# A change to a kernel

A Trainium2 kernel in raw Bass. Each change is traced through the code before it is run; then its result is given, and at the end why.

## The inputs

The reference program's inputs, by name, type and shape:

~~~text
L0_attn_u: float32 [2, 4096, 512]
L0_attn_in_proj_w: float32 [2320, 512]
L0_attn_conv_w: float32 [1280, 4]
L0_attn_conv_b: float32 [1280]
L0_attn_dt_bias: float32 [16]
L0_attn_A_log: float32 [16]
L0_attn_D: float32 [16]
L0_attn_norm_w: float32 [1024]
L0_attn_out_proj_w: float32 [512, 1024]
L0_ffn_fast_b: float32 [16, 16]
L0_ffn_w_fc: float32 [2048, 512]
L0_ffn_w_proj: float32 [512, 2048]
L0_ffn_u: float32 [2048, 16]
L0_ffn_v: float32 [16, 512]
L0_ffn_gate: float32 []
~~~

## The kernel

This version passes the check below. Parts that the changes do not touch are left out, as marked.

~~~python
from contextlib import ExitStack
import concourse.bass as bass
from concourse import mybir
P = 128
F32 = mybir.dt.float32
F32R = mybir.dt.float32r
ALU = mybir.AluOpType
ACT = mybir.ActivationFunctionType
BATCH = 2
SEQ = 4096
DM = 512
KD = DM // P
HEADS = 16
HD = 64
DI = HEADS * HD
NST = 128
TAPS = 4
HIST = TAPS - 1
MX = (DI + 2 * NST) // P
PAIRS = MX // 2
# ... lines 21 to 23 left out
RANK = 16
TOK = 256
CH = TOK // P
# ... lines 27 to 30 left out
NQ = HEADS // QUAD
W_ZX = 2 * DI + 2 * NST
W_ALL = W_ZX + HEADS
Z0, X0, DT0 = 0, DI, W_ZX
G2 = DI // 512
# ... lines 36 to 38 left out
        self.sem, self.per_unit = sem, per_unit
class Unit:
    def __init__(self, it, b):
        self.it, self.b = it, b
        self.n = it * 2 + b
    def back(self, k):
        return Unit(self.it - k // 2, self.b) if k % 2 == 0 else Unit(
            self.it - (k - self.b + 1) // 2, 1 - self.b)
    def ahead(self, k):
        return Unit(self.it + (self.b + k) // 2, (self.b + k) % 2)
    def exists(self):
        return not isinstance(self.n, int) or 0 <= self.n < UNITS
def wait(eng, signal, unit, k):
    value = unit.n * signal.per_unit + k
    if isinstance(value, int) and value <= 0:
        return
    eng.wait_ge(signal.sem, value)
# ... lines 56 to 63 left out
def mm3(pe, out, parts_l, parts_r, first=True, last=True):
    n = len(parts_l[0])
    combos = [(0, 0), (0, 1), (1, 0)]
    ins = None
    for k in range(n):
        for j, (a, b) in enumerate(combos):
            ins = pe.matmul(out, parts_l[a][k], parts_r[b][k],
                            start=first and k == 0 and j == 0, stop=last and k == n - 1 and j == 2)
    return ins
def inverse_root(pool, out, mean_square, eps_t, power_t, unit, added, ready):
    pool.tensor_tensor(out, mean_square, eps_t, ALU.add).then_inc(added.sem, 1)
    wait(pool, added, unit, 1)
    pool.tensor_tensor(out, out, power_t, ALU.pow).then_inc(ready.sem, 1)
def phase1(nc, x, w_in, conv_w, conv_b, dt_bias, a_log, d_skip, ident_d, tri_d, yg):
    with ExitStack() as ctx:
        def sb(name, shape, dt=F32):
            return ctx.enter_context(nc.sbuf_tensor(name, shape, dt))
# ... lines 81 to 84 left out
        def sig(name, per_unit):
            return Signal(sem(name), per_unit)
        w_hi = sb("w_hi", [P, KD, W_ALL], F32R)
        w_lo = sb("w_lo", [P, KD, W_ALL], F32R)
        x_in = sb("x_in", [P, 2, CH, DM])
# ... lines 90 to 92 left out
        raw = sb("raw", [P, 2, MX, TOK + HIST])
        acc = sb("acc", [P, MX, TOK])
        bcT = sb("bcT", [P, 2, 2, TOK])
# ... lines 96 to 105 left out
        ident = sb("ident", [P, P])
        tri = sb("tri", [P, P])
        ones = sb("ones", [P, P])
        sel = sb("sel", [48, HEADS], F32R)
        acsT = sb("acsT", [48, 2, TOK], F32R)
        st = sb("st", [P, 2, CH, 6])
        mv = sb("mv", [P, 2, CH, 2])
        rstd = sb("rstd", [P, 2, CH])
        eps_t = sb("eps_t", [P, CH])
        pace = sb("pace", [P, 1])
        power_t = sb("power_t", [P, CH])
        v = sb("v", [P, 2, CH, HEADS])
        nabs = sb("nabs", [P, 2, CH, HEADS])
        ex = sb("ex", [P, 2, CH, HEADS])
        ln1p = sb("ln1p", [P, 2, CH, HEADS])
        dt = sb("dt", [P, 2, CH, HEADS])
        a = sb("a", [P, 2, CH, HEADS])
# ... lines 123 to 129 stand in the diff
        ps_t = ps("ps_t")
        ps_x = [ps(f"ps_x{i}") for i in range(2)]
        ps_b = [ps(f"ps_b{i}") for i in range(2)]
# ... lines 133 to 135 left out
        c_load = sem("c_load")
        w_hi_done = sem("w_hi_done")
        w_lo_done = sem("w_lo_done")
        setup = sem("setup")
# ... lines 140 to 143 left out
        with nc.Block() as block:
            @block.sync
            def _(sp):
                for k in range(KD):
                    if k >= 2:
                        sp.wait_ge(w_lo_done, k - 1)
                    sp.dma_start(stage(k), w_in[k * P:(k + 1) * P, :]).then_inc(w_load[k % 2], 16)
# ... lines 151 to 157 stand in the diff
                             allow_slow_non_contiguous=True).then_inc(c_load, 16)
            @block.scalar
            def _(act):
# ... lines 161 to 163 left out
                act.wait_ge(c_load, 16 * 7)
                act.activation(neg_a[:, 0, :], neg_a[:, 0, :], ACT.Exp).then_inc(setup_act, 1)
            @block.vector
            def _(dve):
                dve.memset(state[:, :, :], 0.0).then_inc(setup, 1)
                dve.memset(raw[:, :, :, 0:HIST], 0.0).then_inc(setup, 1)
                dve.memset(ones[:, :], 1.0).then_inc(setup, 1)
                dve.memset(acsT[:, :, :].bitcast(F32), 0.0).then_inc(setup, 1)
# ... lines 172 to 178 stand in the diff
                                      ALU.subtract).then_inc(w_lo_done, 1)
                dve.wait_ge(c_load, 16 * 7)
                dve.tensor_copy(sel[0:HEADS, :], ident[0:HEADS, 0:HEADS]).then_inc(setup, 1)
                dve.tensor_copy(sel[32:32 + HEADS, :], ident[32:32 + HEADS, 32:32 + HEADS]).then_inc(setup, 1)
                dve.wait_ge(setup_act, 1)
                dve.tensor_scalar(neg_a[:, 0, :], neg_a[:, 0, :], -1.0, None, ALU.mult).then_inc(setup, 1)
        x_loaded = [sig(f"x_loaded{b}", 8) for b in range(2)]
        ln_step = sig("ln_step", 4)
        rstd_eps = sig("rstd_eps", 1)
        rstd_ready = sig("rstd_ready", 1)
        xn_ready = sig("xn_ready", 2)
        xnT_ps = sig("xnT_ps", 2)
# ... lines 191 to 196 stand in the diff
        dt_ln = sig("dt_ln", 1)
        dt_ready = sig("dt_ready", 1)
        a_ready = sig("a_ready", 1)
        cum_ps = sig("cum_ps", 1)
        cum_step = sig("cum_step", 4)
        cum_ready = sig("cum_ready", 1)
# ... lines 203 to 209 stand in the diff
        x_tok_ready = sig("x_tok_ready", PAIRS)
        z_ps = sig("z_ps", CH * G2)
        zs_ready = sig("zs_ready", CH * G2)
# ... lines 213 to 215 left out
        seg_ready = sig("seg_ready", CH * NQ)
        e_ready = sig("e_ready", CH * NQ)
        s_ready = sig("s_ready", CH * NQ)
        off_ps = sig("off_ps", CH * G2)
        y_off = sig("y_off", CH * G2)
        st_ps = sig("st_ps", CH * G2)
        st_decayed = sig("st_decayed", CH)
        st_added = sig("st_added", CH * G2)
        intra_ps = sig("intra_ps", CH * NQ)
        y_intra = sig("y_intra", CH * G2)
        xdt_ready = sig("xdt_ready", CH)
        xdd_ready = sig("xdd_ready", CH)
        xd_ready = sig("xd_ready", CH)
        y_skip = sig("y_skip", CH)
        y_ready = sig("y_ready", CH)
# ... lines 231 to 240 stand in the diff
            @block.sync
            def _(sp):
                def load(u):
                    if u.exists():
                        wait(sp, xn_ready, u.back(2), CH)
                        sp.dma_start(x_in[:, u.b, :, :], x_v[u.b, u.it]).then_inc(x_loaded[u.b].sem, 16)
                def step(u):
                    load(u.ahead(2))
                    for c in range(CH):
                        wait(sp, y_ready, u, c + 1)
                        sp.dma_start(yg_v[u.b, u.it, c], y[:, c, :]).then_inc(y_stored[c].sem, 16)
                for n in range(2):
                    load(Unit(0, 0).ahead(n))
                over_units(sp, step)
                for c in range(CH):
                    sp.wait_ge(y_stored[c].sem, 16 * UNITS)
            @block.gpsimd
            def _(pool):
                def ln_root(u):
                    if u.exists():
                        wait(pool, ln_step, u, 4)
                        wait(pool, xn_ready, u.back(2), CH)
                        inverse_root(pool, rstd[:, u.b, :], mv[:, u.b, :, 1], eps_t[:, :],
# ... lines 264 to 269 stand in the diff
                        pool.tensor_tensor(
                            xd[:, :].rearrange("p (h d) -> p h d", d=HD),
# ... lines 272 to 278 stand in the diff
            @block.tensor
            def _(pe):
                def x_free(u, use):
                    j = X_ORDER.index(use) - 2
                    w = u if j >= 0 else u.back(1)
                    kind, i = X_ORDER[j % NX]
                    wait(pe, X_FREED[kind], w, i + 1)
                def transpose_xn(u):
                    if not u.exists():
                        return
# ... lines 289 to 295 stand in the diff
                            ins = pe.transpose(ps_t[:, k * P:(k + 1) * P], xn[:, c, k * P:(k + 1) * P],
                                               ident[:, :])
                        ins.then_inc(xnT_ps.sem, 1)
                def xn_parts(c0, n):
                    return [[t[:, k, c0:c0 + n] for k in range(KD)] for t in (xnT_hi, xnT_lo)]
                def w_parts(c0, n):
                    return [[t[:, k, c0:c0 + n] for k in range(KD)] for t in (w_hi, w_lo)]
# ... lines 303 to 312 stand in the diff
                    for m in (2 * i, 2 * i + 1):
                        ins = mm3(pe, bank[:, (m % 2) * TOK:(m % 2 + 1) * TOK],
                                  w_parts(X0 + m * P, P), xn_parts(0, TOK))
                    ins.then_inc(x_ps.sem, 1)
                def cumulate(u):
                    x_free(u, ("cum", 0))
                    wait(pe, a_ready, u, 1)
                    bank = x_bank(u, ("cum", 0))
                    a_u = a[:, u.b, :, :].rearrange("p c h -> p (c h)")
                    pe.matmul(bank[:, 0:CH * HEADS], tri[:, :], a_u, start=True, stop=True)
                    pe.matmul(bank[:, 32:32 + CH * HEADS], ones[:, :], a_u, start=True, stop=True)
                    for c in range(CH):
                        ins = pe.matmul(bank[0:HEADS, (c + 1) * P:(c + 2) * P], a[:, u.b, c, :], tri[:, :],
                                        start=True, stop=True)
                    ins.then_inc(cum_ps.sem, 1)
                def project_z(u, i):
                    x_free(u, ("z", i))
                    c, g = divmod(i, G2)
# ... lines 331 to 350 stand in the diff
                    return ps_y[(c * 5 + i) % 2]
                def c_dot_b(u, c):
                    if c == 0:
                        wait(pe, xc_ready, u, PAIRS)
                    wait(pe, st_added, u, G2 * c - 1)
                    s = slice(c * P, (c + 1) * P)
# ... lines 357 to 365 stand in the diff
                                        acsT[:, u.b, c * P:(c + 1) * P], start=True, stop=True)
                    ins.then_inc(bc_ps.sem, 1)
                def off_diagonal(u, c, g):
                    wait(pe, st_added, u.back(1 + 1), 2 * G2) if c == 0 else None
                    wait(pe, st_added, u, G2 * c)
                    if g == 1:
                        wait(pe, cbm_ready, u, c + 1)
                    pe.matmul(y_bank(c, 1 + g)[:, :], bcT[:, u.b, 1, c * P:(c + 1) * P],
                              state[:, u.b, g * 512:(g + 1) * 512], start=True, stop=True
                              ).then_inc(off_ps.sem, 1)
                def new_state(u, c, g):
                    wait(pe, y_off, u, G2 * c + g + 1)
                    wait(pe, xdd_ready, u, c + 1)
                    if c == 0 and g == 0:
                        wait(pe, x_tok_ready, u, PAIRS)
                    pe.matmul(y_bank(c, 3 + g)[:, :], b_tok[:, u.b, c, :], xdd[:, g * 512:(g + 1) * 512],
                              start=True, stop=True).then_inc(st_ps.sem, 1)
                def intra(u, c, q):
                    if q % 2 == 0:
                        wait(pe, y_intra, u, G2 * c + q // 2)
# ... lines 386 to 390 left out
                        o = (hh % 8) * HD
                        ins = pe.matmul(ps_i[:, o:o + HD], e_buf[:, q % 2, h, :],
                                        xdt[:, hh * HD:(hh + 1) * HD], start=True, stop=True)
# ... lines 394 to 401 stand in the diff
                    intra(u, c, 0)
                    broadcast(u, c, 2)
                    intra(u, c, 1)
                    new_state(u, c, 0)
                    broadcast(u, c, 3)
# ... lines 407 to 409 left out
                    intra(u, c, 3)
                def step(u):
                    n = u.ahead(1)
# ... lines 413 to 448 stand in the diff
            def _(act):
                def xn_high(u):
                    if not u.exists():
# ... lines 452 to 458 stand in the diff
                def softplus(u):
                    wait(act, dt_nabs, u, 1)
                    act.activation(ex[:, u.b], nabs[:, u.b], ACT.Exp).then_inc(dt_ex.sem, 1)
                    wait(act, dt_ex, u, 1)
                    act.activation(ln1p[:, u.b], ex[:, u.b], ACT.Ln, bias=1.0).then_inc(dt_ln.sem, 1)
                def exp_cum(u):
                    wait(act, cum_ready, u, 1)
                    act.activation(ecum[:, u.b], cum[:, u.b], ACT.Exp).then_inc(ecum_ready.sem, 1)
                def raw_copy(u, i):
                    wait(act, x_ps, u, i + 1)
                    wait(act, hist_done, u.back(2), 1)
# ... lines 470 to 477 stand in the diff
                def x_tok_copy(u, i):
# ... lines 479 to 489 stand in the diff
                    wait(act, z_ps, u, i + 1)
                    wait(act, y_ready, u.back(2), CH)
# ... lines 492 to 497 stand in the diff
                        ins = act.activation(e_buf[:, q % 2, h, :], ps_b[q % 2][:, h * P:(h + 1) * P],
                                             ACT.Relu, bias=cum[:, u.b, 0, c, q * QUAD + h:q * QUAD + h + 1],
                                             scale=-1.0)
                    ins.then_inc(seg_ready.sem, 1)
                    wait(act, seg_ready, u, c * NQ + q + 1)
                    act.activation(e_buf[:, q % 2], e_buf[:, q % 2], ACT.Exp, scale=-1.0
                                   ).then_inc(e_ready.sem, 1)
# ... lines 505 to 550 stand in the diff
                def heads(t):
# ... lines 552 to 568 stand in the diff
                        dve.tensor_scalar(xn[:, c, :], x_in[:, b, c, :], mv[:, b, c, 0:1],
                                          rstd[:, b, c:c + 1], ALU.subtract, ALU.mult
                                          ).then_inc(xn_ready.sem, 1)
                def xn_low(u):
                    if not u.exists():
                        return
                    for c in range(CH):
                        wait(dve, hi_ready, u, c + 1)
                        dve.tensor_tensor(xnT_lo[:, :, c * P:(c + 1) * P],
# ... lines 578 to 589 stand in the diff
                def dt_second(u):
                    b = u.b
                    wait(dve, dt_ln, u, 1)
                    dve.scalar_tensor_tensor(dt[:, b], v[:, b], 0.0, ln1p[:, b], ALU.max, ALU.add
                                             ).then_inc(dt_ready.sem, 1)
                    wait(dve, dt_ready, u, 1)
                    dve.tensor_tensor(a[:, b], dt[:, b], neg_a[:, :, :].to_broadcast([P, CH, HEADS]),
                                      ALU.mult).then_inc(a_ready.sem, 1)
                def cum_copy(u):
                    b = u.b
                    bank = x_bank(u, ("cum", 0))
                    acs = bank[:, 0:CH * HEADS].rearrange("p (c h) -> p c h", c=CH)
                    tot = bank[:, 32:32 + CH * HEADS].rearrange("p (c h) -> p c h", c=CH)
                    accT = bank[0:HEADS, P:P + TOK]
                    wait(dve, cum_ps, u, 1)
                    dve.tensor_copy(cum[:, b, 0], acs).then_inc(cum_step.sem, 1)
                    dve.tensor_copy(acsT[0:HEADS, b, :], accT).then_inc(cum_step.sem, 1)
                    dve.tensor_copy(cum[:, b, 2], tot).then_inc(cum_step.sem, 1)
                    wait(dve, cum_step, u, 1)
                    dve.tensor_tensor(cum[:, b, 1], tot, cum[:, b, 0], ALU.subtract
                                      ).then_inc(cum_step.sem, 1)
                    wait(dve, cum_step, u, 2)
                    dve.tensor_tensor(acsT[32:32 + HEADS, b, :], accT, acsT[0:HEADS, b, :].bitcast(F32),
# ... lines 613 to 639 stand in the diff
                    b = u.b
                    wait(dve, cb_ps, u, c + 1)
                    wait(dve, intra_ps, u, c * NQ)
                    wait(dve, st_ps, u, G2 * c)
                    dve.tensor_tensor(cbm[:, c, :], ps_y[(c * 5) % 2][:, 0:P], tri[:, :], ALU.mult
                                      ).then_inc(cbm_ready.sem, 1)
                    if c == 0:
                        wait(dve, x_tok_ready, u, PAIRS)
                        wait(dve, ecum_ready, u, 1)
                    dve.tensor_tensor(heads(xdt[:, :]), heads(x_tok[:, b, c, :]), per_head(dt[:, b, c, :]),
                                      ALU.mult).then_inc(xdt_ready.sem, 1)
                    wait(dve, xdt_ready, u, c + 1)
                    dve.tensor_tensor(heads(xdd[:, :]), heads(xdt[:, :]), per_head(ecum[:, b, 1, c, :]),
                                      ALU.mult).then_inc(xdd_ready.sem, 1)
# ... lines 654 to 660 left out
                def from_state(u, c, g):
                    wait(dve, off_ps, u, G2 * c + g + 1)
# ... lines 663 to 669 left out
                def decay_state(u, c):
                    wait(dve, off_ps, u, G2 * c + 2)
                    wait(dve, st_added, u, G2 * c)
# ... lines 673 to 675 left out
                def add_state(u, c, g):
                    wait(dve, st_ps, u, G2 * c + g + 1)
# ... lines 678 to 681 left out
                def add_intra(u, c, g):
                    wait(dve, intra_ps, u, c * NQ + 2 * g + 2)
                    wait(dve, y_off, u, G2 * c + g + 1)
                    s = y[:, c, g * 512:(g + 1) * 512]
                    dve.tensor_tensor(s, ps_i[:, :], s, ALU.add).then_inc(y_intra.sem, 1)
                def finish(u, c):
                    wait(dve, xd_ready, u, c + 1)
                    wait(dve, y_intra, u, G2 * c + 2)
                    dve.tensor_tensor(y[:, c, :], y[:, c, :], xd[:, :], ALU.add).then_inc(y_skip.sem, 1)
                    wait(dve, y_skip, u, c + 1)
                    if c == 0:
                        wait(dve, zs_ready, u, CH * G2)
                    dve.tensor_tensor(y[:, c, :], y[:, c, :], zs[:, u.b, c, :], ALU.mult
# ... lines 695 to 710 left out
                    add_intra(u, c, 1)
                    finish(u, c)
# ... lines 713 to 755 stand in the diff
def phase2(nc, x, yg, norm_w, w_out, w_fc, w_proj, u_t, v_lr, fast_bt, gate, ident_d, out):
    with ExitStack() as ctx:
        def sb(name, shape, dt=F32):
            return ctx.enter_context(nc.sbuf_tensor(name, shape, dt))
        def sem(name):
            return ctx.enter_context(nc.semaphore(name))
        def sig(name, per_unit):
            return Signal(sem(name), per_unit)
# ... lines 764 to 772 left out
        yT_hi = sb("yT_hi", [P, MI, TOK], F32R)
# ... lines 774 to 784 left out
        ident = sb("ident2", [P, P])
# ... lines 786 to 790 left out
        st = sb("st2", [P, 2, CH, 6])
        mv = sb("mv2", [P, 2, CH, 2])
# ... lines 793 to 797 left out
        pace = sb("pace2", [P, 1])
        power_t = sb("power2_t", [P, CH])
        rms = sb("rms", [P, 2, CH])
        banks = [ctx.enter_context(nc.psum_tensor(f"q{i}", [P, 512], F32)) for i in range(8)]
        ps_t, ps_u, ps_o, ps_d = banks[0:2], banks[2:4], banks[4:6], banks[6:8]
# ... lines 803 to 832 left out
        with nc.Block() as block:
            @block.sync
            def _(sp):
                sp.dma_start(ident[:, :], ident_d).then_inc(const_in, 16)
                sp.dma_start(gate_b[:, :], gate.partition_broadcast(P)).then_inc(const_in, 16)
                sp.dma_start(vr[:, :], v_lr).then_inc(const_in, 16)
                sp.dma_start(fbt[:, :], fast_bt).then_inc(const_in, 16)
                sp.dma_start(nw[:, :], norm_w.rearrange("(m p) -> p m", p=P),
                             allow_slow_non_contiguous=True).then_inc(const_in, 16)
                for h in range(2):
                    sp.dma_start(u_half[h], u_t[:, h * 1024:(h + 1) * 1024]).then_inc(lr_in, 16)
                for n in range(16):
                    if n >= 2:
                        before = n - 2
                        done = before // 8 * 4 + before % 4 + 1
                        sp.wait_ge(abs_done if before // 4 % 2 == 0 else tern_done, done)
                    if n < 8:
                        sp.dma_start(piece(n), fc_v[n % 4]).then_inc(piece_in[n % 2], 16)
# ... lines 851 to 853 left out
                sp.wait_ge(tern_done, 8)
                sp.dma_start(wo_raw, wo_v).then_inc(wo_in, 16)
# ... lines 856 to 901 left out
            def _(dve):
# ... lines 903 to 907 left out
                def ternary(i, w, src, thresholds):
                    loads = 4 * (i // 4) + 2 + i % 4 // 2 + 1
                    dve.wait_ge(piece_in[i % 2], 16 * loads)
                    dve.tensor_tensor(w, src, thresholds, ALU.is_gt).then_inc(tern_step, 1)
# ... lines 912 to 914 left out
                    dve.tensor_tensor(w, w.bitcast(F32), src, ALU.subtract).then_inc(tern_done, 1)
# ... lines 916 to 922 left out
                for j in range(4):
                    dve.tensor_scalar(half[:, j * 512:(j + 1) * 512], banks[j][:, :], 0.5 / DM, 0.5e-5,
                                      ALU.mult, ALU.max).then_inc(half_done, 1)
# ... lines 926 to 928 left out
                for j in range(4):
                    dve.wait_ge(col_ps, j + 1)
                    dve.tensor_scalar(sfc[:, 4 * j:4 * j + 4],
                                      banks[4 + j][:, :].rearrange("p (i t) -> p i t", i=4)[:, :, 0],
                                      2.0, None, ALU.mult).then_inc(col_read, 1)
# ... lines 934 to 936 left out
                for h in range(2):
# ... lines 938 to 941 left out
                    dve.scalar_tensor_tensor(u_half[h], u_half[h], gate_b[0:RANK, 0:1], rec,
                                             ALU.mult, ALU.mult).then_inc(lr_step, 1)
                    dve.wait_ge(lr_step, n + 2)
                    dve.tensor_scalar(u_half[h], u_half[h], 0.5, None, ALU.mult).then_inc(lr_step, 1)
# ... lines 946 to 959 left out
                dve.tensor_scalar(so[:, :], so[:, :], 2.0, None, ALU.mult).then_inc(half_done, 1)
# ... lines 961 to 977 left out
        ln_step = sig("ln2_step", 4)
# ... lines 979 to 983 left out
        xT_ps = sig("x2T_ps", CH)
# ... lines 985 to 1000 left out
        with nc.Block() as block:
            @block.sync
            def _(sp):
                def load(u):
                    if not u.exists():
                        return
                    wait(sp, yT_ps, u.back(2), 4)
                    wait(sp, rms_step, u.back(2), 4)
                    sp.dma_start(y_in[:, u.b], y_v[u.it, u.b]).then_inc(y_loaded[u.b].sem, 16)
                    wait(sp, out_ready, u.back(2), CH)
                    sp.dma_start(x1[:, u.b], x_v[u.it, u.b]).then_inc(xr_loaded[u.b].sem, 16)
                def step(u):
                    for c in range(CH):
                        wait(sp, out_ready, u, c + 1)
                        sp.dma_start(out_v[u.it, u.b, c], o_buf[:, c, :]).then_inc(stored[c].sem, 16)
# ... lines 1016 to 1019 left out
                for c in range(CH):
                    sp.wait_ge(stored[c].sem, 16 * UNITS)
            @block.gpsimd
            def _(pool):
                def roots(u):
# ... lines 1025 to 1027 left out
                    wait(pool, x1_ready, u.back(2), CH)
                    inverse_root(pool, rms[:, u.b, :], msq[:, u.b, :], eps_t[:, :], power_t[:, :],
                                 u, rms_eps, rms_ready)
                    wait(pool, ln_step, u, 4)
                    wait(pool, xn_ready, u.back(2), CH)
# ... lines 1033 to 1037 left out
            def _(pe):
# ... lines 1039 to 1096 left out
                def step(u):
                    n = u.ahead(1)
                    more = n.exists()
# ... lines 1100 to 1122 left out
            def _(act):
# ... lines 1124 to 1144 left out
                def step(u):
                    n = u.ahead(1)
                    more = n.exists()
# ... lines 1148 to 1161 left out
            def _(dve):
# ... lines 1163 to 1193 left out
                def normalise(u):
                    b = u.b
                    for c in range(CH):
                        wait(dve, x1_ready, u, c + 1)
                        dve.bn_stats(st[:, b, c, :], x1[:, b, c, :]).then_inc(ln_step.sem, 1)
                    wait(dve, ln_step, u, CH)
                    dve.memset(pace[:, :], 0.0)
                    for c in range(CH):
                        dve.bn_aggr(mv[:, b, c, :], st[:, b, c, :]).then_inc(ln_step.sem, 1)
                    wait(dve, rstd_ready, u, 1)
                    wait(dve, xT_ps, u.back(1), CH)
                    for c in range(CH):
                        dve.tensor_scalar(xn[:, c, :], x1[:, b, c, :], mv[:, b, c, 0:1],
                                          rstd[:, b, c:c + 1], ALU.subtract, ALU.mult
                                          ).then_inc(xn_ready.sem, 1)
# ... lines 1209 to 1214 left out
                def split_low_rank(u):
                    src = ps_o[0][0:RANK, 0:TOK]
# ... lines 1217 to 1239 left out
                def step(u):
                    n = u.ahead(1)
                    more = n.exists()
# ... lines 1243 to 1310 left out
~~~

## The check

Each version is built for the chip and then run in the instruction-level simulator with its race detector on. The run must end, and the outputs must be finite and agree with the reference within bounds. A version can fail by a data race, a semaphore race, a deadlock, NaN or inf, wrong values, a read of memory that it has not written, or a refusal by the build. The simulator fills memory that was never written with NaN and refuses most reads of bytes that still belong to an earlier tile. The race detector takes semaphore waits and drains, with what follows from them, as order. Queue order serves between TensorE's matmuls and transposes, except in the row-tile case below; on another engine it does not order a compute instruction's write after an earlier compute instruction's read, whatever the distance. It also counts as data races, when nothing orders them, two engines on one PSUM bank and 32-partition quadrant, reads included; two matmuls from different row tiles of one tiling mode into one bank and quadrant; and two Pool instructions in which different Q7 cores both read or both write the same 16 partitions, the cores being counted from each operand's start partition. A wait on an engine's compute instruction covers its earlier compute instructions. Most reads of SBUF or PSUM bytes last written under another tensor's name are refused, padding included.

## Change 1, to the kernel above

~~~diff
--- before.py
+++ after.py
@@ -123,7 +123,8 @@
         cum = sb("cum", [P, 2, 3, CH, HEADS])
         ecum = sb("ecum", [P, 2, 3, CH, HEADS])
         neg_a = sb("neg_a", [P, 1, HEADS])
-        bias_dt = sb("bias_dt", [P, 1, HEADS])
+        bias_dt = sb("bias_dt", [HEADS, 1])
+        vT = sb("vT", [P, TOK])
         d_b = sb("d_b", [P, HEADS])
         cw = sb("cw", [P, MX, TAPS])
         cb = sb("cb", [P, MX])
@@ -151,7 +152,7 @@
                 sp.dma_start(ident[:, :], ident_d).then_inc(c_load, 16)
                 sp.dma_start(tri[:, :], tri_d).then_inc(c_load, 16)
                 sp.dma_start(neg_a[:, 0, :], a_log.partition_broadcast(P)).then_inc(c_load, 16)
-                sp.dma_start(bias_dt[:, 0, :], dt_bias.partition_broadcast(P)).then_inc(c_load, 16)
+                sp.dma_start(bias_dt[:, :], dt_bias.unsqueeze(1)).then_inc(c_load, 16)
                 sp.dma_start(d_b[:, :], d_skip.partition_broadcast(P)).then_inc(c_load, 16)
                 sp.dma_start(cw[:, :, :], conv_w.rearrange("(m p) k -> p m k", p=P)).then_inc(c_load, 16)
                 sp.dma_start(cb[:, :], conv_b.rearrange("(m p) -> p m", p=P),
@@ -172,7 +173,8 @@
                 dve.memset(sel[:, :].bitcast(F32), 0.0).then_inc(setup, 1)
                 dve.memset(eps_t[:, :], LN_EPS).then_inc(setup, 1)
                 dve.memset(power_t[:, :], -0.5).then_inc(setup, 1)
-                dve.wait_ge(setup, 7)
+                dve.memset(vT[:, :], 0.0).then_inc(setup, 1)
+                dve.wait_ge(setup, 8)
                 for k in range(KD):
                     dve.wait_ge(w_hi_done, k + 1)
                     dve.tensor_tensor(w_lo[:, k, :], stage(k), w_hi[:, k, :].bitcast(F32),
@@ -191,6 +193,8 @@
         hi_ready = sig("hi_ready", 2)
         lo_ready = sig("lo_ready", 2)
         dt_ps = sig("dt_ps", 1)
+        dt_vT = sig("dt_vT", 1)
+        vT_ps = sig("vT_ps", 1)
         dt_v = sig("dt_v", 1)
         dt_nabs = sig("dt_nabs", 1)
         dt_ex = sig("dt_ex", 1)
@@ -203,7 +207,8 @@
         ecum_ready = sig("ecum_ready", 1)
         x_ps = sig("x_ps", PAIRS)
         raw_ready = sig("raw_ready", PAIRS)
-        conv_step = sig("conv_step", MX * TAPS)
+        tap_ready = sig("tap_ready", PAIRS)
+        conv_step = sig("conv_step", MX * (TAPS - 1))
         hist_done = sig("hist_done", 1)
         xc_ready = sig("xc_ready", PAIRS)
         xT_ps = sig("xT_ps", PAIRS)
@@ -231,10 +236,11 @@
         y_stored = [sig(f"y_stored{c}", 16) for c in range(CH)]
         x_v = x.rearrange("b (i c p) d -> b i p c d", c=CH, p=P)
         yg_v = yg.rearrange("b (i c p) d -> b i c p d", c=CH, p=P)
-        X_ORDER = [("dt", 0), ("x", 0), ("x", 1), ("cum", 0), ("x", 2), ("x", 3), ("x", 4),
-                   ("z", 0), ("z", 1), ("z", 2), ("z", 3)]
+        X_ORDER = [("dt", 0), ("z", 0), ("z", 1), ("z", 2), ("z", 3), ("x", 0), ("x", 1), ("x", 2),
+                   ("cum", 0), ("x", 3), ("x", 4)]
         NX = len(X_ORDER)
-        X_FREED = {"dt": dt_v, "x": raw_ready, "cum": cum_ready, "z": zs_ready}
+        X_FREED = {"dt": dt_vT, "x": tap_ready, "cum": cum_ready, "z": zs_ready}
+        XT_BANK = [ps_t, ps_b[0], ps_b[1], ps_t, ps_b[0]]
         def x_bank(u, use):
             return ps_x[(u.b * NX + X_ORDER.index(use)) % 2]
         with nc.Block() as block:
@@ -264,6 +270,8 @@
                                      power_t[:, :], u, rstd_eps, rstd_ready)
                 def step(u):
                     for c in range(CH):
+                        if c == 1:
+                            ln_root(u.ahead(2))
                         if c == 0:
                             wait(pool, x_tok_ready, u, PAIRS)
                         wait(pool, y_skip, u, c)
@@ -272,7 +280,6 @@
                             x_tok[:, u.b, c, :].rearrange("p (h d) -> p h d", d=HD),
                             d_b[:, :].unsqueeze(2).to_broadcast([P, HEADS, HD]),
                             ALU.mult).then_inc(xd_ready.sem, 1)
-                    ln_root(u.ahead(2))
                 ln_root(Unit(0, 0))
                 ln_root(Unit(0, 1))
                 over_units(pool, step)
@@ -289,7 +296,7 @@
                     for c in range(CH):
                         wait(pe, xn_ready, u, c + 1)
                         if c == 0:
-                            wait(pe, x_tok_ready, u.back(1), PAIRS)
+                            wait(pe, x_tok_ready, u.back(2), 4)
                         else:
                             wait(pe, lo_ready, u, c)
                         for k in range(KD):
@@ -303,10 +310,13 @@
                 def project_dt(u):
                     x_free(u, ("dt", 0))
                     wait(pe, lo_ready, u, CH)
-                    for c in range(CH):
-                        ins = mm3(pe, x_bank(u, ("dt", 0))[:, c * HEADS:(c + 1) * HEADS],
-                                  xn_parts(c * P, P), w_parts(DT0, HEADS))
-                    ins.then_inc(dt_ps.sem, 1)
+                    mm3(pe, x_bank(u, ("dt", 0))[0:HEADS, 0:TOK], w_parts(DT0, HEADS),
+                        xn_parts(0, TOK)).then_inc(dt_ps.sem, 1)
+                def transpose_dt(u):
+                    wait(pe, dt_vT, u, 1)
+                    for c in range(CH):
+                        ins = pe.transpose(ps_t[:, c * P:(c + 1) * P], vT[:, c * P:(c + 1) * P], ident[:, :])
+                    ins.then_inc(vT_ps.sem, 1)
                 def project_x(u, i):
                     x_free(u, ("x", i))
                     bank = x_bank(u, ("x", i))
@@ -331,20 +341,23 @@
                     mm3(pe, x_bank(u, ("z", i))[:, :], xn_parts(c * P, P),
                         w_parts(Z0 + g * 512, 512)).then_inc(z_ps.sem, 1)
                 def transpose_x(u, i):
+                    bank = XT_BANK[i]
                     if i == 0:
-                        wait(pe, lo_ready, u, CH)
+                        wait(pe, dt_v, u.ahead(1), 1)
+                    elif i < 3:
+                        wait(pe, seg_ready, u, i)
                     else:
-                        wait(pe, x_tok_ready, u, i)
+                        wait(pe, x_tok_ready, u, i - 2)
                     wait(pe, xc_ready, u, i + 1)
                     if i < PAIRS - 1:
                         for c in range(CH):
                             for m in range(2):
                                 o = (c * 2 + m) * P
-                                ins = pe.transpose(ps_t[:, o:o + P], acc[:, 2 * i + m, c * P:(c + 1) * P],
+                                ins = pe.transpose(bank[:, o:o + P], acc[:, 2 * i + m, c * P:(c + 1) * P],
                                                    ident[:, :])
                     else:
                         for c in range(CH):
-                            ins = pe.transpose(ps_t[:, c * P:(c + 1) * P], bcT[:, u.b, 0, c * P:(c + 1) * P],
+                            ins = pe.transpose(bank[:, c * P:(c + 1) * P], bcT[:, u.b, 0, c * P:(c + 1) * P],
                                                ident[:, :])
                     ins.then_inc(xT_ps.sem, 1)
                 def y_bank(c, i):
@@ -357,9 +370,13 @@
                     pe.matmul(y_bank(c, 0)[:, 0:P], bcT[:, u.b, 0, s], bcT[:, u.b, 1, s],
                               start=True, stop=True).then_inc(cb_ps.sem, 1)
                 def broadcast(u, c, q):
+                    if not u.exists():
+                        return
                     wait(pe, seg_ready, u, c * NQ + q - 1)
                     if c == 0 and q == 0:
                         wait(pe, cum_ready, u, 1)
+                    if c == 0 and q == 2:
+                        wait(pe, x_tok_ready, u, PAIRS)
                     for h in range(QUAD):
                         ins = pe.matmul(ps_b[q % 2][:, h * P:(h + 1) * P],
                                         sel[:, q * QUAD + h:q * QUAD + h + 1].to_broadcast([48, P]),
@@ -394,8 +411,9 @@
                     ins.then_inc(intra_ps.sem, 1)
                 def scan(u, c, fill):
                     c_dot_b(u, c)
-                    broadcast(u, c, 0)
-                    broadcast(u, c, 1)
+                    if c:
+                        broadcast(u, c, 0)
+                        broadcast(u, c, 1)
                     fill(0)
                     off_diagonal(u, c, 0)
                     off_diagonal(u, c, 1)
@@ -413,36 +431,42 @@
                     more = n.exists()
                     if more:
                         project_dt(n)
+                    for i in range(CH * G2):
+                        if more:
+                            project_z(n, i)
+                            if i == 0:
+                                transpose_dt(n)
+                        transpose_x(u, i)
+                    transpose_x(u, 4)
                     def fill0(k):
                         if more:
                             project_x(n, k)
-                            if k == 1:
-                                cumulate(n)
                     def fill1(k):
                         if more:
                             project_x(n, 2 + k)
-                            if k == 1:
+                            if k == 0:
+                                cumulate(n)
+                            else:
                                 project_x(n, 4)
                     scan(u, 0, fill0)
                     scan(u, 1, fill1)
                     if more:
-                        for i in range(CH * G2):
-                            project_z(n, i)
-                            transpose_x(n, i)
-                        transpose_x(n, 4)
+                        broadcast(n, 0, 0)
+                        broadcast(n, 0, 1)
                         transpose_xn(n.ahead(1))
                 u0 = Unit(0, 0)
                 transpose_xn(u0)
                 project_dt(u0)
-                project_x(u0, 0)
-                project_x(u0, 1)
-                cumulate(u0)
-                for i in range(2, PAIRS):
-                    project_x(u0, i)
                 for i in range(CH * G2):
                     project_z(u0, i)
-                    transpose_x(u0, i)
-                transpose_x(u0, 4)
+                    if i == 0:
+                        transpose_dt(u0)
+                for i in range(PAIRS):
+                    if i == 3:
+                        cumulate(u0)
+                    project_x(u0, i)
+                broadcast(u0, 0, 0)
+                broadcast(u0, 0, 1)
                 transpose_xn(u0.ahead(1))
                 over_units(pe, step)
             @block.scalar
@@ -452,7 +476,7 @@
                         return
                     for c in range(CH):
                         wait(act, xnT_ps, u, c + 1)
-                        wait(act, z_ps, u.back(1), CH * G2)
+                        wait(act, x_ps, u.back(1), PAIRS)
                         act.activation(xnT_hi[:, :, c * P:(c + 1) * P],
                                        ps_t[:, :].rearrange("p (k t) -> p k t", k=KD),
                                        ACT.Copy).then_inc(hi_ready.sem, 1)
@@ -470,8 +494,17 @@
                     act.activation(raw[:, u.b, 2 * i:2 * i + 2, HIST:HIST + TOK],
                                    x_bank(u, ("x", i))[:, :].rearrange("p (m t) -> p m t", m=2),
                                    ACT.Copy).then_inc(raw_ready.sem, 1)
+                    wait(act, xT_ps, u.back(1), min(i + 1, 4))
+                    if i == 4:
+                        wait(act, xc_ready, u.back(1), PAIRS)
+                    for s in range(2):
+                        m = 2 * i + s
+                        ins = act.activation(acc[:, m, :], x_bank(u, ("x", i))[:, s * TOK:(s + 1) * TOK],
+                                             ACT.Identity, bias=cb[:, m:m + 1],
+                                             scale=cw[:, m, TAPS - 1:TAPS])
+                    ins.then_inc(tap_ready.sem, 1)
                 def silu_x(u, i):
-                    wait(act, conv_step, u, 2 * TAPS * (i + 1))
+                    wait(act, conv_step, u, 2 * (TAPS - 1) * (i + 1))
                     src = acc[:, 2 * i:2 * i + 2, :]
                     dst = src if i < PAIRS - 1 else bcT[:, u.b, :, :]
                     act.activation(dst, src, ACT.Silu).then_inc(xc_ready.sem, 1)
@@ -479,11 +512,11 @@
                     wait(act, xT_ps, u, i + 1)
                     if i < PAIRS - 1:
                         act.activation(x_tok[:, u.b, :, i * 256:(i + 1) * 256],
-                                       ps_t[:, :].rearrange("p (c d) -> p c d", c=CH),
+                                       XT_BANK[i][:, :].rearrange("p (c d) -> p c d", c=CH),
                                        ACT.Copy).then_inc(x_tok_ready.sem, 1)
                     else:
                         act.activation(b_tok[:, u.b, :, :],
-                                       ps_t[:, 0:CH * P].rearrange("p (c d) -> p c d", c=CH),
+                                       XT_BANK[i][:, 0:CH * P].rearrange("p (c d) -> p c d", c=CH),
                                        ACT.Copy).then_inc(x_tok_ready.sem, 1)
                 def silu_z(u, i):
                     c, g = divmod(i, G2)
@@ -492,6 +525,8 @@
                     act.activation(zs[:, u.b, c, g * 512:(g + 1) * 512], x_bank(u, ("z", i))[:, :],
                                    ACT.Silu).then_inc(zs_ready.sem, 1)
                 def decay(u, c, q):
+                    if not u.exists():
+                        return
                     wait(act, bc_ps, u, c * NQ + q + 1)
                     wait(act, intra_ps, u, c * NQ + q - 1)
                     for h in range(QUAD):
@@ -505,46 +540,46 @@
                 def step(u):
                     n = u.ahead(1)
                     more = n.exists()
-                    decay(u, 0, 0)
-                    if more:
+                    for i in range(PAIRS):
+                        silu_x(u, i)
+                        if i:
+                            x_tok_copy(u, i - 1)
+                        if more and i < CH * G2:
+                            silu_z(n, i)
+                    x_tok_copy(u, 4)
+                    decay(u, 0, 2)
+                    if more:
+                        raw_copy(n, 0)
+                    decay(u, 0, 3)
+                    if more:
+                        raw_copy(n, 1)
                         softplus(n)
-                    decay(u, 0, 1)
-                    if more:
-                        raw_copy(n, 0)
-                    decay(u, 0, 2)
-                    decay(u, 0, 3)
-                    if more:
-                        raw_copy(n, 1)
-                        exp_cum(n)
                     decay(u, 1, 0)
                     decay(u, 1, 1)
                     if more:
                         raw_copy(n, 2)
                     decay(u, 1, 2)
+                    if more:
+                        exp_cum(n)
                     decay(u, 1, 3)
                     if more:
                         raw_copy(n, 3)
                         raw_copy(n, 4)
-                        silus(n)
-                def silus(n):
-                    for i in range(CH * G2):
-                        silu_x(n, i)
-                        silu_z(n, i)
-                        if i:
-                            x_tok_copy(n, i - 1)
-                    silu_x(n, 4)
-                    x_tok_copy(n, 3)
-                    x_tok_copy(n, 4)
-                    xn_high(n.ahead(1))
+                        decay(n, 0, 0)
+                        decay(n, 0, 1)
+                        xn_high(n.ahead(1))
                 u0 = Unit(0, 0)
                 xn_high(u0)
+                for i in range(CH * G2):
+                    silu_z(u0, i)
                 softplus(u0)
-                raw_copy(u0, 0)
-                raw_copy(u0, 1)
-                exp_cum(u0)
-                for i in range(2, PAIRS):
+                for i in range(PAIRS):
                     raw_copy(u0, i)
-                silus(u0)
+                    if i == 2:
+                        exp_cum(u0)
+                decay(u0, 0, 0)
+                decay(u0, 0, 1)
+                xn_high(u0.ahead(1))
                 over_units(act, step)
             @block.vector
             def _(dve):
@@ -552,17 +587,21 @@
                     return t.rearrange("p (h d) -> p h d", d=HD)
                 def per_head(t, n=HEADS):
                     return t.unsqueeze(2).to_broadcast([P, n, HD])
+                def statistics(u):
+                    if not u.exists():
+                        return
+                    b = u.b
+                    dve.wait_ge(x_loaded[b].sem, (u.it + 1) * 16)
+                    for c in range(CH):
+                        dve.bn_stats(st[:, b, c, :], x_in[:, b, c, :]).then_inc(ln_step.sem, 1)
+                    wait(dve, ln_step, u, CH)
+                    dve.memset(pace[:, :], 0.0)
+                    for c in range(CH):
+                        dve.bn_aggr(mv[:, b, c, :], st[:, b, c, :]).then_inc(ln_step.sem, 1)
                 def normalise(u):
                     if not u.exists():
                         return
                     b = u.b
-                    dve.wait_ge(x_loaded[b].sem, (u.it + 1) * 16)
-                    for c in range(CH):
-                        dve.bn_stats(st[:, b, c, :], x_in[:, b, c, :]).then_inc(ln_step.sem, 1)
-                    wait(dve, ln_step, u, CH)
-                    dve.memset(pace[:, :], 0.0)
-                    for c in range(CH):
-                        dve.bn_aggr(mv[:, b, c, :], st[:, b, c, :]).then_inc(ln_step.sem, 1)
                     wait(dve, rstd_ready, u, 1)
                     wait(dve, xnT_ps, u.back(1), CH)
                     for c in range(CH):
@@ -578,12 +617,15 @@
                                           ps_t[:, :].rearrange("p (k t) -> p k t", k=KD),
                                           xnT_hi[:, :, c * P:(c + 1) * P].bitcast(F32), ALU.subtract
                                           ).then_inc(lo_ready.sem, 1)
+                def dt_bias(u):
+                    wait(dve, dt_ps, u, 1)
+                    dve.tensor_scalar(vT[0:HEADS, :], x_bank(u, ("dt", 0))[0:HEADS, 0:TOK], bias_dt[:, 0:1], None,
+                                      ALU.add).then_inc(dt_vT.sem, 1)
                 def dt_first(u):
                     b = u.b
-                    wait(dve, dt_ps, u, 1)
-                    dve.tensor_tensor(v[:, b], x_bank(u, ("dt", 0))[:, 0:CH * HEADS].rearrange(
-                        "p (c h) -> p c h", c=CH), bias_dt[:, :, :].to_broadcast([P, CH, HEADS]), ALU.add
-                        ).then_inc(dt_v.sem, 1)
+                    wait(dve, vT_ps, u, 1)
+                    dve.tensor_copy(v[:, b], ps_t[:, 0:CH * P].rearrange("p (c h) -> p c h", c=CH)[:, :, 0:HEADS]
+                                    ).then_inc(dt_v.sem, 1)
                     wait(dve, dt_v, u, 1)
                     dve.scalar_tensor_tensor(nabs[:, b], v[:, b], -1.0, v[:, b], ALU.mult, ALU.min
                                              ).then_inc(dt_nabs.sem, 1)
@@ -613,27 +655,20 @@
                                       ALU.subtract).then_inc(cum_ready.sem, 1)
                 def convolve(u, i):
                     b = u.b
-                    wait(dve, raw_ready, u, i + 1)
-                    if i == 0:
-                        wait(dve, xc_ready, u.back(1), PAIRS)
-                        wait(dve, xT_ps, u.back(1), PAIRS - 1)
-                    k0 = i * 2 * TAPS
-                    for j in range(TAPS):
-                        tap = TAPS - 1 - j
+                    wait(dve, tap_ready, u, i + 1)
+                    k0 = i * 2 * (TAPS - 1)
+                    for j in range(TAPS - 1):
+                        tap = TAPS - 2 - j
                         for s in range(2):
                             m = 2 * i + s
-                            src = raw[:, b, m, tap:tap + TOK]
-                            if j == 0:
-                                ins = dve.tensor_scalar(acc[:, m, :], src, cw[:, m, tap:tap + 1],
-                                                        cb[:, m:m + 1], ALU.mult, ALU.add)
-                            else:
+                            if j:
                                 wait(dve, conv_step, u, k0 + 2 * j + s - 1)
-                                ins = dve.scalar_tensor_tensor(acc[:, m, :], src, cw[:, m, tap:tap + 1],
-                                                               acc[:, m, :], ALU.mult, ALU.add)
-                            ins.then_inc(conv_step.sem, 1)
+                            dve.scalar_tensor_tensor(acc[:, m, :], raw[:, b, m, tap:tap + TOK],
+                                                     cw[:, m, tap:tap + 1], acc[:, m, :],
+                                                     ALU.mult, ALU.add).then_inc(conv_step.sem, 1)
                 def keep_history(u):
                     b = u.b
-                    wait(dve, conv_step, u, MX * TAPS)
+                    wait(dve, conv_step, u, MX * (TAPS - 1))
                     dve.tensor_copy(raw[:, b, :, 0:HIST], raw[:, b, :, TOK:TOK + HIST]
                                     ).then_inc(hist_done.sem, 1)
                 def prepare(u, c):
@@ -713,43 +748,47 @@
                 def step(u):
                     n = u.ahead(1)
                     more = n.exists()
+                    if more:
+                        dt_bias(n)
+                    convolve(u, 3)
+                    if more:
+                        dt_first(n)
+                    convolve(u, 4)
+                    keep_history(u)
                     def fill0(k):
                         if not more:
                             return
                         if k == 0:
-                            dt_first(n)
+                            statistics(n.ahead(1))
                         elif k == 1:
+                            convolve(n, 0)
+                        else:
                             dt_second(n)
-                        else:
-                            convolve(n, 0)
-                            cum_copy(n)
                     def fill1(k):
                         if not more:
                             return
                         if k == 0:
                             convolve(n, 1)
                         elif k == 1:
+                            normalise(n.ahead(1))
+                            cum_copy(n)
+                        else:
                             convolve(n, 2)
-                        else:
-                            convolve(n, 3)
-                            convolve(n, 4)
-                            keep_history(n)
                     scan(u, 0, fill0)
                     scan(u, 1, fill1)
                     if more:
-                        normalise(n.ahead(1))
                         xn_low(n.ahead(1))
                 u0 = Unit(0, 0)
+                statistics(u0)
                 normalise(u0)
                 xn_low(u0)
+                dt_bias(u0)
                 dt_first(u0)
                 dt_second(u0)
-                convolve(u0, 0)
-                convolve(u0, 1)
+                statistics(u0.ahead(1))
+                for i in range(3):
+                    convolve(u0, i)
                 cum_copy(u0)
-                for i in range(2, PAIRS):
-                    convolve(u0, i)
-                keep_history(u0)
                 normalise(u0.ahead(1))
                 xn_low(u0.ahead(1))
                 over_units(dve, step)
~~~

### Trace

1. The hunks, in order.
 - `bias_dt` becomes `[HEADS, 1]`, `vT` `[P, TOK]` is new, and the bias DMA uses `unsqueeze(1)`.
 - `vT` is memset and the setup wait goes from 7 to 8.
 - New signals are `dt_vT`, `vT_ps` and `tap_ready`; `conv_step` now counts `MX * (TAPS - 1)`.
 - `X_ORDER` is permuted, `X_FREED` is altered, and `XT_BANK` puts x transposes on `ps_t`, `ps_b[0]`, `ps_b[1]`.
 - Pool: `ln_root(u.ahead(2))` moves to `c == 1`.
 - TensorE: `transpose_xn` waits on `x_tok_ready` of `u.back(2)`; dt is projected transposed, then `transpose_dt`; `transpose_x` has new waits; `broadcast` of chunk 0's q 0 and 1 moves a unit earlier; `step` and prologue are reordered.
 - ScalarE: `xn_high` waits on `x_ps`; `raw_copy` also writes the first tap to `acc`; `step` is reordered.
 - VectorE: `statistics` is split off, `dt_bias` is new, `convolve` does three taps, `step` is reordered.

2. Constants and new operands. `MX` = (1024+256)/128 = 10, `PAIRS` = 5, `CH` = 2. With SEQ/TOK = 16 and two batches, 32 units follow if `UNITS` counts them all; its line is left out. The setup memsets number 8 with `vT`, matching `setup, 8`. `vT` rows 16 to 127 are zero from the memset, so `pe.transpose` of 128 rows reads written bytes. `bias_dt` has 16 rows and serves `vT[0:HEADS, :]`, both from partition 0. `c_load` still counts 7 loads. The dt matmul writes 16 by 256 fp32, 1 KiB of one bank. These close.

3. `ps_x` rotation. Eleven uses alternate banks, and `u.b * NX` flips parity between units. dt is index 0, so j = -2 selects `("x", 3)` of `u.back(1)`, `tap_ready` 4; z0 selects `("x", 4)`. `tap_ready` follows both reads of the bank, since ScalarE's `raw` copy comes before the two tap activations. `cumulate` (index 8) waits on x1's `tap_ready` of this unit, and x4 (index 10) waits on `cum_ready`, the last read in `cum_copy`. No opening.

4. `acc`: does `raw_copy(n, i)` overwrite data still read? It waits `xT_ps` of `u` to `min(i + 1, 4)`, so the transpose of pair i has read it; pair 4 waits `xc_ready` 5, the Silu into `bcT`. `convolve` then waits `tap_ready`. Within it, j = 1, s = 0 waits k0 + 1 and s = 1 waits k0 + 2, the previous tap of the same m each time. `silu_x` waits 6(i+1), which is right. `keep_history` waits for 30 and gates the next `raw` write through `hist_done`. Ordered.

5. `ps_t` and `ps_b`. `project_dt(n)` waits `lo_ready` CH, so `ps_t` has been read by `xn_low` before `transpose_dt(n)`. `dt_first` reads it and increments `dt_v`; `transpose_x(u, 0)` waits on that. `transpose_x(u, 1)` and `(u, 2)` wait `seg_ready` 1 and 2, the decay reads of `ps_b[0]` and `ps_b[1]`. Pair 3 waits copy 0, and pair 4 waits copy 1. `broadcast(u, 0, 2)` waits `x_tok_ready` 5, and `transpose_xn` at the end of the step waits four copies. The Trainium skill says two engines in one bank and quadrant at once raise a collision; each handover here has a semaphore.

6. Statistics and pacing. `statistics(u+2)` waits `x_loaded`, which SP starts only after `xn_ready` of `u`, so `mv` and `st` are free. Pool computes its root at `c == 1` before waiting on `y_skip` 1. VectorE's `normalise` in `fill1(1)` therefore gets `rstd_ready` without needing chunk 1 to finish. No cycle here.

7. First trip, `u` = 0. Prologue TensorE issues dt, z0 with `transpose_dt`, z1 to z3, x0 to x2, `cumulate`, x3, x4, two broadcasts and `transpose_xn(1)`. ScalarE has Silu of z, softplus, five `raw_copy`, `exp_cum` after i = 2, decays and `xn_high(1)`. VectorE supplies `dt_vT`, `dt_v`, `a_ready`, then `cum_ready`. Each wait has its producer earlier in this order. In the step, `dt_bias(1)`, `convolve(0, 3)` and `dt_first(1)` feed `transpose_x(0, 0)`, which needs `dt_v` = 1 + 1 = 2. VectorE has made 2 increments, units 0 and 1. It passes.

8. Middle trip, unit 10: the wait is for 11 + 1 = 12, and `dt_first(11)` in the same VectorE step makes the 12th increment. ScalarE's `silu_z(n, i)` waits `y_ready` of unit 9, which is done by then. That also guards the reuse of `x_tok[:, u.b]`. No stall.

9. Last trip: what does `wait(pe, dt_v, u.ahead(1), 1)` ask when no next unit exists? The calls `transpose_x(u, i)` and `transpose_x(u, 4)` stand outside `if more:`, so they are issued for the last unit too. `ahead(1)` of the last unit has `n` = `UNITS`, and the value is `UNITS * 1 + 1`. The helper `wait` skips only values at or below 0 and has no `exists()` test. So TensorE waits for `UNITS + 1` (33 for 32 units).

10. The increments of `dt_v`: only `dt_first` makes one, a single `then_inc(dt_v.sem, 1)`. It is called for `u0` in the prologue and for `n` under `if more:`. The last step has `more` false, so the total is `UNITS`. The wait cannot be met. Could `over_units`, which is left out, skip the last unit? SP waits `y_stored` for `16 * UNITS`, and each store needs `y_ready` of its unit, so every unit is stepped. The old `transpose_x` waited on `lo_ready` of its own unit, which always existed; the new wait names the following one.

11. Consequence. TensorE stops before the last unit's first x transpose. `xT_ps` stays short, so ScalarE stops in `x_tok_copy(u, 0)`; `x_tok_ready` never reaches its count, Pool and VectorE stop in their waits on it, and SP never sees `y_ready`.

12. Weighing. The bank sharing, the `acc` reuse and the moved pool root close on their waits. The unreachable `dt_v` count is certain on every schedule and is met near the end of phase 1; no race was found before it. The forecast is a hang in the last unit's step.

Verdict before the run: it deadlocks (chance of passing: 4 in 100).

### Result

The version deadlocked.

~~~text
DeadlockException: Deadlock detected!
simulate(): machine quiescent with 13 timeline(s) still parked — deadlock:
  The program has branches, so an instruction said to be still to come may never run.
  Core 0: PE is stuck at I-2476 (EventSemaphore, just before kernel.py:356): dt_v (Sem119) is 32 and must be >= 33. Everything found on this core that adds to it has run; DVE I-4617 (TensorCopy, kernel.py:627) is the last in program order.
  Core 0: ACT is stuck at I-3528 (Activation, kernel.py:514): xT_ps (Sem135) is 155 and must be >= 156. PE I-2480 (Matmult, kernel.py:356) would add 1, but comes 4 instructions after I-2476, where PE is stuck; 4 more instructions would add to it.
  C
~~~

## Trying a fix

Steps 9 and 10 found it: `dt_v` is 32 where PE needs 33, and ACT's `xT_ps` stays at 155 of 156; the message is cut after that. A repair must ask for `dt_v` of the next unit only if that unit exists; other printed `ahead` uses are guarded.

~~~diff
--- before.py
+++ after.py
@@ -344,5 +344,6 @@
                     bank = XT_BANK[i]
                     if i == 0:
-                        wait(pe, dt_v, u.ahead(1), 1)
+                        if u.ahead(1).exists():
+                            wait(pe, dt_v, u.ahead(1), 1)
                     elif i < 3:
                         wait(pe, seg_ready, u, i)
~~~

The last unit no longer asks for a 33rd increment. Its `ps_t` is free without that wait: no `transpose_dt` precedes it in that step, and `broadcast(u, 0, 2)` of the unit before waited for all five `x_tok_ready` copies. The remaining risk is a fault in the last unit's scan or in phase 2, which the deadlock kept from running. Phase 2 is unchanged, so a pass is likely. Chance of passing: 88 in 100.

The patched version passed the check.

The run confirms the cause, and the patch cures the fault: the last unit is stepped and phase 2 runs to the end; the patched version was not run on a chip. All units with a successor keep the `dt_v` wait, so no part of the change is given up. The guard works only where the number of the last unit is a plain integer, because `exists()` is true for any other; `over_units`, which sets it, is left out, and the pass shows that it is one. Testing `exists()` inside `wait` would be another place, touching every call of that helper. The change's other hunks were tested only together.

## Why change 1 failed

The deciding rule, that a wait beyond the total of its semaphore's increments is never met, comes from the code and the message. Before the change `wait(pe, lo_ready, u, CH)` named the unit itself, whose count is always produced. A chip would hang too: the Trainium skill's page "Debugging Trainium Hangs" lists unsatisfiable semaphore waits as a cause.

The trace in hindsight. The verdict was right, by the real cause. Steps 9 and 10 decided it and hold; step 9's 32 units are confirmed. Step 11 has one clause that is likely false, "Pool and VectorE stop in their waits on it", as to VectorE: `prepare` first meets `wait(dve, cb_ps, u, c + 1)`, and `c_dot_b`, which feeds it, stands behind the stuck TensorE wait. VectorE's `scan` is partly left out, so its order there is not shown. Step 10's doubt about `over_units` is settled: the last unit was stepped. The patched version's pass agrees with step 12, which found no race before the hang.

To carry over. When a wait names a following unit, compute its value for the last unit against the total increments of that semaphore, and check whether the call stands inside a guard that tests whether the following unit exists.
